# A change to a kernel

A Trainium2 kernel in raw Bass. Each change is traced through the code before it is run; then its result is given, and at the end why.

## The inputs

From the reference program:

~~~python
kernel_name = 'mk_decoder_preln_d1_seqx_r8_4a6620'
~~~

The reference program's inputs, by name, type and shape:

~~~text
x: float32 [16, 128, 128]
ctx_1024: float32 [16, 128, 128]
L0_attn_Wq: float32 [128, 128]
L0_attn_Wk: float32 [128, 128]
L0_attn_Wv: float32 [128, 128]
L0_attn_Wo: float32 [128, 128]
L0_attn_alpha: float32 [1]
L0_xattn_Wq: float32 [128, 128]
L0_xattn_bq: float32 [128]
L0_xattn_Wk: float32 [128, 128]
L0_xattn_bk: float32 [128]
L0_xattn_Wv: float32 [128, 128]
L0_xattn_bv: float32 [128]
L0_xattn_Wo: float32 [128, 128]
L0_xattn_bo: float32 [128]
L0_ffn_w_gate: float32 [384, 128]
L0_ffn_w_up: float32 [384, 128]
L0_ffn_w_down: float32 [128, 384]
~~~

## The kernel

This version passes the check below. Parts that the changes do not touch are left out, as marked.

~~~python
import math
import concourse.bass as bass
from concourse import mybir
from contextlib import ExitStack
fp32 = mybir.dt.float32
bf16 = mybir.dt.bfloat16
ALU = mybir.AluOpType
ACT = mybir.ActivationFunctionType
AX = mybir.AxisListType
B, S, D, H, HD = 16, 128, 128, 16, 8
F = 384
FC = F // 128
GB = 4
NG = B // GB
GT = GB * S
UPB = 4
HPU = H // UPB
NU = B * UPB
UI = 8
RING = 2
VW = 16
PEEL = 2
LAGS = {
    "self": dict(maxima=0, shift=0, exps=2, turn=3, copy_probT=1, pv=4, copy_o=2, turn_out=5, normalise=4, turn_on=7, copy_onT=7, project_out=8, residual=6),
    "cross": dict(maxima=1, shift=1, exps=2, turn=3, copy_probT=4, pv=5, copy_o=6, turn_out=7, normalise=8, turn_on=9, copy_onT=10, project_out=11, residual=12),
}
PARTS = 3
QROWS = PARTS * HD
PROD = PARTS * QROWS
NRM = 2 * PARTS
EPS = 1e-5
MASKED = -1e30
MAGIC = 12582912.0
QMAX = 32767.0
SQRT_HD = float(HD) ** 0.5
PACKS = {
    "early": {"ident": 128, "w_q": 128, "w_qs": 128, "w_k": 128, "w_ks": 128, "w_v": 128, "cos": 128, "sin": 128, "headsum": 32, "alpha": 1},
    "late": {"wx_k": 128, "wx_v": 128, "wx_q": 128, "w_o": 128, "wx_o": 128, "bvB": 128, "boB": 128, "bandf": 128,
             "bq": 1, "bk": 1},
}
def wait(eng, sem, count):
    if isinstance(count, int) and count <= 0:
        return
    eng.wait_ge(sem, count)
def build(nc, a, out):
    rows_self = nc.dram_tensor("rows_self", (B, 2, (2 * PARTS - 1) * HD + NRM, H, S), bf16, kind="Internal").ap()
    rows_cross = nc.dram_tensor("rows_cross", (B, 2, (2 * PARTS - 1) * HD, H, S), bf16, kind="Internal").ap()
    ctx = ExitStack()
    with ctx:
        def sb(name, shape, dt=fp32):
            return ctx.enter_context(nc.sbuf_tensor(name, shape, dt))
        t, sems = {}, []
        def sem(name):
            sems.append(nc.alloc_semaphore(name=name))
            return sems[-1]
        def free_semaphores():
            nc.clear_and_free_semaphores(sems)
            nc.all_engine_barrier()
            sems.clear()
        t["sem"], t["rows_self"], t["rows_cross"] = sem, rows_self, rows_cross
        t["x"] = sb("x_sb", [128, B, D])
        t["v_self"] = sb("v_self", [128, B, D])
        t["v_cross"] = sb("v_cross", [128, B, D])
        t["w_ffn"] = sb("w_ffn", [128, 3, F])
        t["wT"] = sb("wT", [128, 3, FC, 128])
        t["wscale"], t["winv"] = sb("wscale", [128, 3 * F // 32]), sb("winv", [128, 3 * F // 32])
        for pack, columns in PACKS.items():
            t[pack] = sb(pack, [128, sum(columns.values())])
            at = 0
            for n, w in columns.items():
                t[n] = t[pack][:, at:at + w]
                at += w
        for n in ("eps", "magic", "negmagic"):
            t[n] = sb(n + "_sb", [128, 1])
        t["band"] = sb("band_sb", [128, 128], bf16)
        t["identb"] = sb("identb_sb", [128, 128], bf16)
        t["w_qc"], t["headsums"] = sb("w_qc", [128, 256]), sb("headsums", [128, 64])
        for n in ("score_scale", "inv_scale", "nquarter"):
            t[n] = sb(n, [128, 1])
        stages = []
        with ExitStack() as scope:
            t["ps"] = scope.enter_context(nc.psum_tensor("banks", [128, 8, 512], fp32))
            self_attention = attend(nc, t, "self", rows_self, scope)
            with ExitStack() as early:
                prepare(nc, t, a, early)
                first = project(nc, t, ("self", "ctx"), a, early)
            second = project(nc, t, ("xq",), a, scope)
            stages = [first, self_attention, second, attend(nc, t, "cross", rows_cross, scope)]
            block = scope.enter_context(nc.Block())
            @block.sync
            def _(sp):
                for stage in stages:
                    stage["sync"](sp)
            @block.vector
            def _(dve):
                for stage in stages:
                    stage["vector"](dve)
            @block.tensor
            def _(pe):
                for stage in stages:
                    stage["tensor"](pe)
            @block.scalar
            def _(act):
                nc.scalar.preload_act_table_set("natural_log_exp_and_others")
                for stage in stages:
                    stage["scalar"](act)
            @block.gpsimd
            def _(pool):
                for stage in stages:
                    stage["gpsimd"](pool)
        free_semaphores()
        ffn(nc, t, out)
def project(nc, t, kinds, a, ctx):
    front_of = {"self": 1, "xq": 1, "ctx": 0}
    nts = {"self": 2, "ctx": 1, "xq": 1}
    sides_of = {"self": (0, 1), "ctx": (1,), "xq": (0,)}
    rows_of = {"self": t["rows_self"], "ctx": t["rows_cross"], "xq": t["rows_cross"]}
    def sb(name, shape, dt=fp32):
        return ctx.enter_context(nc.sbuf_tensor(f"P{kinds[0]}_{name}", shape, dt))
    def two(name, shape, dt=fp32):
        return {K: [sb(f"{K}_{name}{s}", [128] + [nts[K]] * (shape[0] == "nt") + shape[1:], dt) for s in range(2)] for K in kinds}
    def sems(name, users=("self", "ctx", "xq")):
        return {K: t["sem"](f"P{K}_{name}") for K in kinds if K in users}
    xn = {K: [sb(f"{K}_xn{s}", [128, GB, D]) for s in range(2)] for K in kinds if K != "ctx"}
    xT = two("xT", [1, GT])
    full = two("full", ["nt", GT])
    rest = two("rest", ["nt", GT])
    part = [two(f"part{p}_", ["nt", GT], bf16) for p in range(PARTS)]
    stats, meanvar = sb("stats", [128, GB, 6]), sb("meanvar", [128, GB, 2])
    logvar, rstd, spare = sb("logvar", [128, GB]), sb("rstd", [128, GB]), sb("spare", [128, 1])
    rot = [sb(f"rot{s}", [128, 2, 2, GT]) for s in range(2)] if "self" in kinds else None
    square = sb("square", [128, 2, GT]) if "self" in kinds else None
    nrest = sb("nrest", [64, GT])
    npart = [sb(f"npart{s}", [64, PARTS, GT], bf16) for s in range(2)]
    ps = t["ps"]
    TB, QB, VB, NB, XB = (0, 1, 5, 6, 7) if "self" in kinds else (2, None, None, None, 1)
    normed, valued = ("self", "xq"), ("self", "ctx")
    stat_done, aggr_done, log_done, rstd_done, xn_done = (sems(n, normed) for n in ("stats", "aggr", "log", "rstd", "xn"))
    xT_ready, xT_copied = sems("xT_ready"), sems("xT_copied")
    q_ready, k_ready, v_ready, v_copied = sems("q_ready"), sems("k_ready", ("self",)), sems("v_ready", valued), sems("v_copied", valued)
    rot_q, rot_k, square_done, n_ready, npart_done, nrest_done = \
        (sems(n, ("self",)) for n in ("rot_q", "rot_k", "square", "norms", "npart", "nrest"))
    full_done, rest_done, biased = sems("full"), sems("rest"), sems("biased", ("ctx", "xq"))
    part_done = [sems(f"part{p}") for p in range(PARTS)]
    stored = [sems(f"group{g}_stored") for g in range(NG)]
    copies = {"self": (1, 1, 0), "ctx": (1, 1, 0), "xq": (0, 0, 0)}
    all_stored = {"self": 16 * (2 * PARTS + 2 + 2 * PARTS), "ctx": 16 * (PARTS + 2), "xq": 16 * PARTS}
    t["stored_" + kinds[0]] = [[(stored[g][K], all_stored[K]) for K in kinds] for g in range(NG)]
    def wait_stored(eng, K, g):
        if g >= 2:
            eng.wait_ge(stored[g - 2][K], all_stored[K])
    if "self" in kinds:
        t["banks_free_self"] = ((xT_copied["ctx"], NG), (rot_k["self"], NG), (v_copied["ctx"], NG), (full_done["ctx"], NG),
                                (nrest_done["self"], 2 * NG))
        t["v_ready_self"], t["v_ready_cross"] = (v_copied["self"], NG), (biased["ctx"], NG)
    else:
        t["xq_left_bank"], t["x_biased"] = (full_done["xq"], NG), (biased["xq"], NG)
    items = [(K, g) for g in range(NG) for K in kinds]
    def walk(*stages):
        top = max(lag for lag, _ in stages)
        for j in range(len(items) + top):
            for lag, stage in stages:
                if 0 <= j - lag < len(items):
                    stage(*items[j - lag])
    def bank_turn(K, g):
        users = [k for k in kinds if k != "xq"] or kinds
        n = users.index(K)
        return (users[n - 1], g + 1) if n else (users[-1], g)
    def sync(sp):
        if "ctx" in kinds:
            t["load"](sp)
        def store(K, g):
            rows, sides = rows_of[K], sides_of[K]
            for p in range(PARTS):
                wait(sp, part_done[p][K], g + 1)
                for n, s in enumerate(sides):
                    src = part[p][K][g % 2][:, n, :].rearrange("p (b s) -> p b s", b=GB)
                    for slot in (p, p + PARTS) if s == 1 and copies[K][p] else (p,):
                        sp.dma_start(rows[g * GB:(g + 1) * GB, s, slot * HD:(slot + 1) * HD, :, :].rearrange("b d h s -> (d h) b s"),
                                     src).then_inc(stored[g][K], 16)
            if K == "self":
                wait(sp, npart_done[K], 3 * g + 3)
                for s, r0 in ((0, QROWS), (1, (2 * PARTS - 1) * HD + PARTS)):
                    for r in range(PARTS):
                        sp.dma_start(rows[g * GB:(g + 1) * GB, s, r0 + r, :, :].rearrange("b h s -> h b s"),
                                     npart[g % 2][32 * s:32 * s + H, r, :].rearrange("h (b s) -> h b s", b=GB)).then_inc(stored[g][K], 16)
        walk((0, store))
    def vector(dve):
        if "self" in kinds:
            t["scale"](dve)
        def statistics(K, g):
            if not front_of[K]:
                return
            if K == "self":
                dve.wait_ge(t["x_in"][g], 16)
            else:
                dve.wait_ge(t["residual_self"], GB * (g + 1))
            wait(dve, aggr_done[K], g)
            for b in range(GB):
                last = dve.bn_stats(stats[:, b, :], t["x"][:, g * GB + b, :])
            last.then_inc(stat_done[K], 1)
            wait(dve, stat_done[K], g + 1)
            wait(dve, xn_done[K], g)
            for b in range(GB):
                last = dve.bn_aggr(meanvar[:, b, :], stats[:, b, :])
            last.then_inc(aggr_done[K], 1)
        def normalise(K, g):
            if not front_of[K]:
                return
            wait(dve, rstd_done[K], g + 1)
            wait(dve, xT_ready[K], g - 1)
            for b in range(GB):
                last = dve.tensor_scalar(xn[K][g % 2][:, b, :], t["x"][:, g * GB + b, :], meanvar[:, b, 0:1], rstd[:, b:b + 1],
                                         ALU.subtract, ALU.mult)
            last.then_inc(xn_done[K], 1)
        def rotate(K, g):
            if K != "self":
                return
# ... lines 219 to 221 left out
            for n, (ready, done) in enumerate(((q_ready[K], rot_q[K]), (k_ready[K], rot_k[K]))):
# ... lines 223 to 228 left out
                last.then_inc(done, 1)
        def split(K, g):
            s = g % 2
            wait(dve, rest_done[K], g + 1)
            wait_stored(dve, K, g)
            dve.tensor_copy(part[1][K][s][:, :, :], rest[K][s][:, :, :]).then_inc(part_done[1][K], 1)
        def split_norms(K, g):
            if K != "self":
                return
            s = g % 2
            psn, hi, mid, lo = ps[0:64, NB, :], npart[s][:, 0, :], npart[s][:, 1, :], npart[s][:, 2, :]
            wait(dve, n_ready[K], g + 1)
            wait_stored(dve, K, g)
            wait(dve, npart_done[K], 3 * g)
            dve.tensor_copy(hi, psn).then_inc(npart_done[K], 1)
            dve.wait_ge(npart_done[K], 3 * g + 1)
            dve.tensor_tensor(nrest[:, :], psn, hi, ALU.subtract).then_inc(nrest_done[K], 1)
            dve.wait_ge(nrest_done[K], 2 * g + 1)
            dve.tensor_scalar(nrest[:, :], nrest[:, :], t["nquarter"][0:64, :], None, ALU.add).then_inc(nrest_done[K], 1)
            dve.wait_ge(nrest_done[K], 2 * g + 2)
            dve.tensor_copy(mid, nrest[:, :]).then_inc(npart_done[K], 1)
            dve.wait_ge(npart_done[K], 3 * g + 2)
            dve.tensor_tensor(lo, nrest[:, :], mid, ALU.subtract).then_inc(npart_done[K], 1)
        walk((0, statistics), (2, split), (1, rotate), (0, normalise), (2, split_norms))
        if "self" in kinds:
            t["wait_late"](dve)
            dve.tensor_copy(t["band"][:, :], t["bandf"][:, :]).then_inc(t["band_ready"], 1)
            dve.tensor_copy(t["identb"][:, :], t["ident"][:, :]).then_inc(t["band_ready"], 1)
            t["weight_steps"](dve)
    def tensor(pe):
        def turn(K, g):
            if K == "self" and g == 0:
                pe.wait_ge(t["scaled"], 6)
            if K == "ctx":
                pe.wait_ge(t["ctx_in"][g], 16)
            else:
                wait(pe, xn_done[K], g + 1)
            if K == "xq" and g == 0:
                for done, n in t["banks_free_xq"]:
                    pe.wait_ge(done, n)
            other, n = bank_turn(K, g)
            wait(pe, xT_copied[other], n)
            for b in range(GB):
                src = t["context"][:, g * GB + b, :] if K == "ctx" else xn[K][g % 2][:, b, :]
                last = nc.tensor.transpose(ps[:, TB, b * 128:(b + 1) * 128], src, t["ident"][:, :])
            last.then_inc(xT_ready[K], 1)
        def multiply(K, g):
            x = xT[K][g % 2]
            if K == "ctx" and g == 0:
                t["wait_late"](pe)
            wait(pe, xT_copied[K], g + 1)
            if K == "self":
                for n, (ws, ready, free) in enumerate((((t["w_qc"][:, 0:128], t["w_qc"][:, 128:256]), q_ready[K], rot_q[K]), ((t["w_k"], t["w_ks"]), k_ready[K], rot_k[K]))):
                    wait(pe, free, g)
                    for m, w in enumerate(ws):
                        last = nc.tensor.matmul(ps[:, QB + 2 * n + m, :], w, x[:, :], start=True, stop=True)
                    last.then_inc(ready, 1)
            else:
                wait(pe, full_done[K], g)
                nc.tensor.matmul(ps[:, XB, :], t["wx_k" if K == "ctx" else "wx_q"][:, :], x[:, :],
                                 start=True, stop=True).then_inc(q_ready[K], 1)
            if K != "xq":
                other, n = bank_turn(K, g)
                wait(pe, v_copied[other], n)
                for b in range(GB):
                    last = nc.tensor.matmul(ps[:, VB, b * 128:(b + 1) * 128], x[:, b * 128:(b + 1) * 128],
                                            t["w_v" if K == "self" else "wx_v"][:, :], start=True, stop=True)
                last.then_inc(v_ready[K], 1)
        def norms(K, g):
            if K != "self":
                return
            wait(pe, square_done[K], g + 1)
            wait(pe, nrest_done[K], 2 * g)
            for n in range(2):
                last = nc.tensor.matmul(ps[32 * n:32 * n + 32, NB, :], t["headsums"][:, 32 * n:32 * n + 32], square[:, n, :], start=True, stop=True)
            last.then_inc(n_ready[K], 1)
        walk((1, multiply), (0, turn), (2, norms))
    def scalar(act):
        if "self" in kinds:
            act.wait_ge(t["const_set"], 4)
            act.wait_ge(t["early_in"], 16)
            act.activation(t["score_scale"][:, :], t["alpha"][:, :], ACT.Exp,
                           scale=math.log(SQRT_HD / math.log(1.0 + HD))).then_inc(t["scaled"], 1)
        def deviations(K, g):
            if not front_of[K]:
                return
            wait(act, aggr_done[K], g + 1)
            wait(act, rstd_done[K], g)
            act.activation(logvar[:, :], meanvar[:, :, 1], ACT.Ln, bias=t["eps"][:, :]).then_inc(log_done[K], 1)
            wait(act, log_done[K], g + 1)
            wait(act, xn_done[K], g)
            act.activation(rstd[:, :], logvar[:, :], ACT.Exp, scale=-0.5).then_inc(rstd_done[K], 1)
        def copy_xT(K, g):
            wait(act, xT_ready[K], g + 1)
            wait(act, q_ready[K] if K == "xq" else v_ready[K], g - 1)
            act.activation(xT[K][g % 2][:, :], ps[:, TB, :], ACT.Copy).then_inc(xT_copied[K], 1)
        def copy_v(K, g):
            s = g % 2
            if K != "self":
                if K == "ctx" and g == 0:
                    t["wait_late"](act)
                wait(act, q_ready[K], g + 1)
                wait(act, rest_done[K], g - 1)
                act.activation(full[K][s][:, 0, :], ps[:, XB, :], ACT.Identity,
                               bias=t["bk" if K == "ctx" else "bq"][:, :]).then_inc(full_done[K], 1)
            if K != "xq":
                wait(act, v_ready[K], g + 1)
                act.activation(t["v_self" if K == "self" else "v_cross"][:, g * GB:(g + 1) * GB, :],
                               ps[:, VB, :].rearrange("p (b d) -> p b d", b=GB), ACT.Copy).then_inc(v_copied[K], 1)
        def split(K, g):
            s = g % 2
            wait(act, full_done[K], g + 1)
            wait_stored(act, K, g)
            act.activation(part[0][K][s][:, :, :], full[K][s][:, :, :], ACT.Copy).then_inc(part_done[0][K], 1)
            if K == "self":
                wait(act, n_ready[K], g)
                act.activation(square[:, :, :], full[K][s][:, :, :], ACT.Square).then_inc(square_done[K], 1)
        walk((0, deviations), (2, split), (0, copy_xT), (1, copy_v))
    def gpsimd(pool):
        if "self" in kinds:
            t["constants"](pool)
        def rotated(K, g):
            if K == "self":
                s = g % 2
                wait(pool, rot_q[K], g + 1)
                wait(pool, rot_k[K], g + 1)
                wait(pool, square_done[K], g - 1)
                wait(pool, rest_done[K], g - 1)
                pool.tensor_tensor(full[K][s][:, :, :], rot[s][:, :, 0, :], rot[s][:, :, 1, :], ALU.add).then_inc(full_done[K], 1)
        def bias(K, g):
            if K == "xq":
                wait(pool, xn_done[K], g + 1)
                xg = t["x"][:, g * GB:(g + 1) * GB, :]
                pool.tensor_tensor(xg, xg, t["boB"][:, :].unsqueeze(1).to_broadcast([128, GB, D]), ALU.add).then_inc(biased[K], 1)
            if K == "ctx":
                if g == 0:
                    t["wait_late"](pool)
                wait(pool, v_copied[K], g + 1)
                vg = t["v_cross"][:, g * GB:(g + 1) * GB, :]
                pool.tensor_tensor(vg, vg, t["bvB"][:, :].unsqueeze(1).to_broadcast([128, GB, D]), ALU.add).then_inc(biased[K], 1)
        def split_rest(K, g):
            s = g % 2
            wait(pool, part_done[0][K], g + 1)
            wait(pool, part_done[2][K], g - 1)
            pool.tensor_tensor(rest[K][s][:, :, :], full[K][s][:, :, :], part[0][K][s][:, :, :], ALU.subtract).then_inc(rest_done[K], 1)
        def split_low(K, g):
            s = g % 2
            wait(pool, part_done[1][K], g + 1)
            wait(pool, rest_done[K], g + 1)
            wait_stored(pool, K, g)
            pool.tensor_tensor(part[2][K][s][:, :, :], rest[K][s][:, :, :], part[1][K][s][:, :, :], ALU.subtract).then_inc(part_done[2][K], 1)
        walk((2, split_rest), (1, rotated), (2, split_low), (1, bias))
    return dict(sync=sync, vector=vector, tensor=tensor, scalar=scalar, gpsimd=gpsimd)
def prepare(nc, t, a, ctx):
    sem = t["sem"]
    def sb(name, shape, dt=fp32):
        return ctx.enter_context(nc.sbuf_tensor(name, shape, dt))
    n = 3 * F // 32
    t["context"], ones = sb("context", [128, B, D]), sb("ones", [B, H * S], bf16)
    wabs, wscale, winv = sb("wabs", [128, n]), t["wscale"], t["winv"]
    blocks = t["w_ffn"][:, :, :].rearrange("p m (b e) -> p (m b) e", e=32)
    flat = t["w_ffn"][:, :, :].rearrange("p m f -> p (m f)")
    t["band_ready"] = sem("band_ready")
    t["early_in"], t["late_in"], t["ffn_loaded"] = sem("early_in"), sem("late_in"), sem("ffn_loaded")
    t["x_in"], t["ctx_in"] = ([sem(f"{name}_in{g}") for g in range(NG)] for name in ("x", "ctx"))
    t["const_set"], t["ones_stored"], t["scaled"] = sem("const_set"), sem("ones_stored"), sem("scaled")
    deq, turned, kept = sem("weights_dequantised"), sem("weights_transposed"), sem("weights_copied")
    rows_self = t["rows_self"]
    def load(sp):
        def tokens(name, dst, g, done):
            sp.dma_start(dst[:, g * GB:(g + 1) * GB, :], a[name][g * GB:(g + 1) * GB, :, :].rearrange("b s d -> s b d")).then_inc(done[g], 16)
        tokens("x", t["x"], 0, t["x_in"])
        sp.dma_start(t["early"][:, :], a["early"]).then_inc(t["early_in"], 16)
        tokens("ctx", t["context"], 0, t["ctx_in"])
        tokens("x", t["x"], 1, t["x_in"])
        sp.dma_start(t["late"][:, :], a["late"]).then_inc(t["late_in"], 16)
        for g in range(1, NG):
            tokens("ctx", t["context"], g, t["ctx_in"])
            if g + 1 < NG:
                tokens("x", t["x"], g + 1, t["x_in"])
        for c, name in enumerate(("w_gate", "w_up")):
            sp.dma_start(t["w_ffn"][:, c, :].rearrange("p (c i) -> p c i", c=FC),
                         a[name].rearrange("(c p) i -> p c i", p=128)).then_inc(t["ffn_loaded"], 16)
        sp.dma_start(t["w_ffn"][:, 2, :], a["w_down"]).then_inc(t["ffn_loaded"], 16)
        sp.wait_ge(t["const_set"], 4)
        for s, r in ((0, QROWS + PARTS), (1, (2 * PARTS - 1) * HD)):
            for row in range(r, r + PARTS):
                sp.dma_start(rows_self[:, s, row, :, :].rearrange("b h s -> b (h s)"), ones[:, :]).then_inc(t["ones_stored"], 16)
    def wait_late(eng):
        eng.wait_ge(t["late_in"], 16)
    def scale(dve):
        c, scaled = t["score_scale"][:, :], t["scaled"]
        dve.wait_ge(scaled, 1)
        dve.reciprocal(t["inv_scale"][:, :], c).then_inc(scaled, 1)
        dve.tensor_scalar(t["w_qc"][:, :], t["early"][:, 128:384], c, None, ALU.mult).then_inc(scaled, 1)
        dve.tensor_scalar(t["nquarter"][:, :], c, -EPS / 4, None, ALU.mult).then_inc(scaled, 1)
        dve.wait_ge(scaled, 4)
        dve.tensor_scalar(t["headsums"][:, 0:32], t["headsum"], t["inv_scale"][:, :], None, ALU.mult).then_inc(scaled, 1)
        dve.tensor_scalar(t["headsums"][:, 32:64], t["headsum"], c, None, ALU.mult).then_inc(scaled, 1)
    def constants(pool):
        pool.memset(t["eps"][:, :], EPS).then_inc(t["const_set"], 1)
        pool.memset(t["magic"][:, :], MAGIC).then_inc(t["const_set"], 1)
        pool.memset(t["negmagic"][:, :], -MAGIC).then_inc(t["const_set"], 1)
        pool.memset(ones[:, :], 1.0).then_inc(t["const_set"], 1)
    def weight_steps(dve):
        dve.wait_ge(t["ffn_loaded"], 48)
        dve.tensor_reduce(wabs[:, :], blocks, AX.X, ALU.max, apply_absolute_value=True).then_inc(deq, 1)
        dve.wait_ge(deq, 1)
        dve.tensor_scalar(wscale[:, :], wabs[:, :], 1.0 / 7.0, 1e-12, ALU.mult, ALU.max).then_inc(deq, 1)
        dve.wait_ge(deq, 2)
        dve.reciprocal(winv[:, :], wscale[:, :]).then_inc(deq, 1)
    def dequantise(pool):
        pool.wait_ge(deq, 3)
        pool.tensor_tensor(blocks, blocks, winv[:, :].unsqueeze(2).to_broadcast([128, n, 32]), ALU.mult).then_inc(deq, 1)
        pool.wait_ge(deq, 4)
        pool.tensor_scalar(flat, flat, 1.0, MAGIC, ALU.mult, ALU.add).then_inc(deq, 1)
        pool.wait_ge(deq, 5)
        pool.tensor_scalar(flat, flat, -MAGIC, 1.0, ALU.add, ALU.mult).then_inc(deq, 1)
        pool.wait_ge(deq, 6)
        pool.tensor_tensor(blocks, blocks, wscale[:, :].unsqueeze(2).to_broadcast([128, n, 32]), ALU.mult).then_inc(deq, 1)
    def turn_weights(pe):
        pe.wait_ge(deq, 7)
        for m in range(3):
            for c in range(FC):
                last = nc.tensor.transpose(t["ps"][:, 1 + m, c * 128:(c + 1) * 128], t["w_ffn"][:, m, c * 128:(c + 1) * 128], t["ident"][:, :])
            last.then_inc(turned, 1)
    def copy_weights(act):
        for m in range(3):
            act.wait_ge(turned, m + 1)
            act.activation(t["wT"][:, m, :, :], t["ps"][:, 1 + m, 0:F].rearrange("p (c o) -> p c o", c=FC), ACT.Copy).then_inc(kept, 1)
    t.update(load=load, weight_steps=weight_steps, wait_late=wait_late, scale=scale, constants=constants, dequantise=dequantise, turn_weights=turn_weights,
             copy_weights=copy_weights)
def attend(nc, t, kind, rows, ctx):
    selfk = kind == "self"
    LAG = LAGS[kind]
    KR = PROD + NRM if selfk else PROD
    nrow = (2 * PARTS - 1) * HD
    def sb(name, shape, dt=fp32):
        return ctx.enter_context(nc.sbuf_tensor(f"{kind}A_{name}", shape, dt))
    def bank(n, parts, width):
        return t["ps"][:, n, :].rearrange("p (a b) -> p a b", a=parts, b=width)
    def sem(name, used=True):
        return t["sem"](f"{kind}A_{name}") if used else None
# ... lines 472 to 491 left out
    v_init, vaug_ready, o_init = sem("v_init"), sem("vaug_ready"), sem("o_init", selfk)
    qk_ready, d_ready = sem("qk_ready"), sem("d_ready", selfk)
    sq_done, ln_done, r_done = (sem(n, selfk) for n in ("square_done", "log_done", "recip_done"))
    mul_done, score_done = sem("mul_done", selfk), sem("score_done", selfk)
    max_done, sub_done, exp_done = sem("max_done"), sem("sub_done"), sem("exp_done")
    pt_ready, pt_copied, pv_done = sem("probT_ready"), sem("probT_copied"), sem("pv_done")
    o_copied, ot_ready, rden_done, on_done = sem("o_copied"), sem("o_transposed"), sem("rden_done"), sem("on_done")
    ont_ready, ont_copied, y_ready, res_done = sem("onT_ready"), sem("onT_copied"), sem("y_ready"), sem("res_done")
    per_batch = 6 * 16
    if selfk:
        t["residual_self"] = res_done
        t["banks_free_xq"] = ((ln_done, NU), (sq_done, NU))
        t["banks_free_cross"] = ((pt_copied, NU), (o_copied, B), (on_done, B), (res_done, B))
    def exists(i, k):
        return not isinstance(i, int) or 0 <= UI * i + k < NU
    def walk(eng, step):
        for i in range(PEEL):
            for u in range(UI):
                step(i, u)
        with eng.Fori(PEEL, NU // UI) as i:
            for u in range(UI):
                step(i, u)
        for u in range(max(LAG.values())):
            step(NU // UI, u)
    def sync(sp):
        def load(i, s):
            b = 2 * i + s
            wait(sp, qk_ready, UPB * (b - 1))
            if selfk:
                wait(sp, d_ready, UPB * (b - 1))
            for r in range(PARTS):
                extra = NRM if selfk and r == PARTS - 1 else 0
                q0 = r * QROWS
                sp.dma_start(qrows[s][q0:q0 + QROWS + extra, :, :],
                             rows[b, 0, 0:QROWS + extra, :, :]).then_inc(rows_in[s], 16)
                sp.dma_start(krows[s][q0:q0 + QROWS + extra, :, :],
                             rows[b, 1, r * HD:r * HD + QROWS + extra, :, :]).then_inc(rows_in[s], 16)
        groups = t["stored_" + ("self" if selfk else "xq")]
        if selfk:
            sp.wait_ge(t["ones_stored"], 32 * PARTS)
        else:
            for group in t["stored_self"]:
                for done, n in group:
                    sp.wait_ge(done, n)
        for done, n in groups[0]:
            sp.wait_ge(done, n)
        for s in range(2):
            load(0, s)
        for group in groups[1:]:
            for done, n in group:
                sp.wait_ge(done, n)
        with sp.Fori(1, B // 2) as i:
            for s in range(2):
                load(i, s)
    def tensor(pe):
        def scores(i, k):
            if not exists(i, k):
# ... lines 549 to 554 left out
            else:
                wait(pe, sub_done, n - 1)
                nc.tensor.matmul(p_qk[k % 2][:, :, :], t["identb"][:, :], t["band"][:, :].unsqueeze(1).to_broadcast([128, HPU, S]),
                                 start=True, stop=False)
            for j in range(HPU):
                h = g * HPU + j
                last = nc.tensor.matmul(p_qk[k % 2][:, j, :], qrows[s][0:PROD, h, :], krows[s][0:PROD, h, :],
                                        start=selfk, stop=selfk or j == HPU - 1)
            last.then_inc(qk_ready, 1)
            if selfk:
                wait(pe, ln_done, n)
                for j in range(HPU):
                    h = g * HPU + j
                    last = nc.tensor.matmul(p_d[:, j, :], qrows[s][:, h, :], krows[s][:, h, :], start=True, stop=True)
                last.then_inc(d_ready, 1)
        def turn(i, k):
            if not exists(i, k):
                return
            n = UI * i + k
            wait(pe, exp_done, n + 1)
            wait(pe, pt_copied, n - 1)
            for j in range(HPU):
                last = nc.tensor.transpose(p_pt[k % 2][:, j, :], prob[k % RING][:, j, :], t["ident"][:, :])
            last.then_inc(pt_ready, 1)
        def pv(i, k):
# ... lines 580 to 588 left out
            for j in range(HPU):
                last = nc.tensor.matmul(p_o[32 * j:32 * j + VW, g, :], vaug[s][:, g * HPU + j, :], probT[k % 2][:, j, :],
                                        start=True, stop=True)
            last.then_inc(pv_done, 1)
        def turn_out(i, k):
            if k % UPB != UPB - 1 or not exists(i, k):
                return
            b = 2 * i + k // UPB
            wait(pe, o_copied, b + 1)
            wait(pe, on_done, b)
            for g in range(UPB):
                last = nc.tensor.transpose(p_x[:, 4 * g:4 * g + 4, :].rearrange("p h e -> p (h e)"), oT[:, g, :], t["ident"][:, :])
            last.then_inc(ot_ready, 1)
        def turn_on(i, k):
            if k % UPB != UPB - 1 or not exists(i, k):
                return
            b = 2 * i + k // UPB
            wait(pe, on_done, b + 1)
            wait(pe, res_done, b)
            nc.tensor.transpose(p_y[:, 0, :], on[:, :, :].rearrange("p h d -> p (h d)"), t["ident"][:, :]).then_inc(ont_ready, 1)
        def project_out(i, k):
            if k % UPB != UPB - 1 or not exists(i, k):
                return
            b = 2 * i + k // UPB
            wait(pe, ont_copied, b + 1)
            nc.tensor.matmul(p_y[:, 1, :], onT[:, :], t["w_o" if selfk else "wx_o"][:, :], start=True, stop=True).then_inc(y_ready, 1)
        def step(i, u):
            scores(i, u)
            pv(i, u - LAG["pv"])
            turn(i, u - LAG["turn"])
            turn_out(i, u - LAG["turn_out"])
            turn_on(i, u - LAG["turn_on"])
            project_out(i, u - LAG["project_out"])
        for done, n in t["banks_free_" + kind]:
            pe.wait_ge(done, n)
        if not selfk:
            pe.wait_ge(*t["xq_left_bank"])
            pe.wait_ge(t["band_ready"], 2)
        walk(pe, step)
        if not selfk:
            for done in (sub_done, pt_copied):
                pe.wait_ge(done, NU)
            t["turn_weights"](pe)
    def scalar(act):
        def reciprocals(i, k):
            if not exists(i, k):
                return
            n = UI * i + k
            wait(act, d_ready, n + 1)
            wait(act, r_done, n + 1 - RING)
            act.activation(logd[k % RING][:, :, :], p_d[:, :, :], ACT.Ln, scale=-2.0).then_inc(ln_done, 1)
            wait(act, qk_ready, n + 1)
            wait(act, mul_done, n + 1 - RING)
            act.activation(square[k % RING][:, :, :], p_qk[k % 2][:, :, :], ACT.Square).then_inc(sq_done, 1)
            wait(act, ln_done, n + 1)
            act.activation(recd[k % RING][:, :, :], logd[k % RING][:, :, :], ACT.Exp, scale=-1.0).then_inc(r_done, 1)
        def exps(i, k):
            if not exists(i, k):
                return
            n = UI * i + k
            wait(act, sub_done, n + 1)
            wait(act, pt_ready, n + 1 - RING)
            act.activation(prob[k % RING][:, :, :], shifted[k % RING][:, :, :], ACT.Exp, scale=1.0 if selfk else 1.0 / SQRT_HD).then_inc(exp_done, 1)
        def copy_probT(i, k):
            if not exists(i, k):
                return
            n = UI * i + k
            wait(act, pt_ready, n + 1)
            wait(act, pv_done, n - 1)
            act.activation(probT[k % 2][:, :, :], p_pt[k % 2][:, :, :], ACT.Copy).then_inc(pt_copied, 1)
        def copy_o(i, k):
            if k % UPB != UPB - 1 or not exists(i, k):
                return
            b = 2 * i + k // UPB
            wait(act, pv_done, UI * i + k + 1)
            wait(act, ot_ready, b)
            act.activation(oT[:, :, :], p_o[:, :, :], ACT.Copy).then_inc(o_copied, 1)
        def copy_onT(i, k):
            if k % UPB != UPB - 1 or not exists(i, k):
                return
            b = 2 * i + k // UPB
            wait(act, ont_ready, b + 1)
            wait(act, y_ready, b)
            act.activation(onT[:, :], p_y[:, 0, :], ACT.Copy).then_inc(ont_copied, 1)
        def step(i, u):
            if not selfk:
                copy_o(i, u - LAG["copy_o"])
            if selfk:
                reciprocals(i, u)
            exps(i, u - LAG["exps"])
            if not selfk:
                copy_probT(i, u - LAG["copy_probT"])
            copy_onT(i, u - LAG["copy_onT"])
        walk(act, step)
        if not selfk:
            t["copy_weights"](act)
    def gpsimd(pool):
        for s in range(2):
            pool.memset(vaug[s][:, :, :], 0.0).then_inc(v_init, 1)
            pool.wait_ge(v_init, 2 * s + 1)
            pool.memset(vaug[s][:, :, HD:HD + 1], 1.0).then_inc(v_init, 1)
        pool.wait_ge(v_init, 4)
        def step(i, k):
            if not exists(i, k):
                return
            n, b, s = UI * i + k, 2 * i + k // UPB, (k // UPB) % 2
            if k % UPB == 0:
                pool.wait_ge(v_init, 4)
                wait(pool, pv_done, n - UPB)
                pool.tensor_copy(vaug[s][:, :, 0:HD], t["v_self" if selfk else "v_cross"][:, b, :].rearrange("p (h d) -> p h d", h=H))\
                    .then_inc(vaug_ready, 1)
            if not selfk:
                if isinstance(n, int) and n == UPB:
                    t["dequantise"](pool)
                return
            wait(pool, sq_done, n + 1)
            wait(pool, r_done, n + 1)
            wait(pool, sub_done, n + 1 - RING)
            pool.tensor_tensor(score[k % RING][:, :, :], square[k % RING][:, :, :], recd[k % RING][:, :, :], ALU.mult).then_inc(mul_done, 1)
            pool.wait_ge(v_init, 4)
            wait(pool, mul_done, n + 1)
            pool.affine_select(out=score[k % RING][:, :, :], in_=score[k % RING][:, :, :], compare_op=ALU.is_ge, fill=MASKED,
                               base=0, pattern=[[0, HPU], [-1, S]], channel_multiplier=1).then_inc(score_done, 1)
        pool.wait_ge(*t["v_ready_" + kind])
        walk(pool, step)
    def vector(dve):
        if selfk:
            for done, n in t["banks_free_self"]:
# ... lines 717 to 720 left out
        def maxima(i, k):
            if not exists(i, k):
                return
            wait(dve, ready, UI * i + k + 1)
            wait(dve, sub_done, UI * i + k + 1 - RING)
            dve.tensor_reduce(rowmax[k % RING][:, :], src[k % len(src)][:, :, :], AX.X, ALU.max).then_inc(max_done, 1)
        def shift(i, k):
            if not exists(i, k):
                return
            n = UI * i + k
            wait(dve, max_done, n + 1)
            wait(dve, exp_done, n + 1 - RING)
            dve.tensor_tensor(shifted[k % RING][:, :, :], src[k % len(src)][:, :, :],
                              rowmax[k % RING][:, :].unsqueeze(2).to_broadcast([128, HPU, S]), ALU.subtract).then_inc(sub_done, 1)
        def copy_probT(i, k):
            if not exists(i, k):
                return
            n = UI * i + k
            wait(dve, pt_ready, n + 1)
            wait(dve, pv_done, n - 1)
            dve.tensor_copy(probT[k % 2][:, :, :], p_pt[k % 2][:, :, :]).then_inc(pt_copied, 1)
        def copy_o(i, k):
            if k % UPB != UPB - 1 or not exists(i, k):
                return
            b = 2 * i + k // UPB
            wait(dve, pv_done, UI * i + k + 1)
            wait(dve, ot_ready, b)
            dve.tensor_copy(oT[:, :, :], p_o[:, :, :]).then_inc(o_copied, 1)
        def normalise(i, k):
            if k % UPB != UPB - 1 or not exists(i, k):
                return
            b = 2 * i + k // UPB
            wait(dve, ot_ready, b + 1)
            wait(dve, on_done, b)
            dve.reciprocal(rden[:, :], p_x[:, :, HD]).then_inc(rden_done, 1)
            wait(dve, rden_done, b + 1)
            wait(dve, ont_ready, b)
            dve.tensor_tensor(on[:, :, :], p_x[:, :, 0:HD], rden[:, :].unsqueeze(2).to_broadcast([128, H, HD]),
                              ALU.mult).then_inc(on_done, 1)
        def residual(i, k):
            if k % UPB != UPB - 1 or not exists(i, k):
                return
            b = 2 * i + k // UPB
            if not selfk and isinstance(b, int) and b == 0:
                dve.wait_ge(*t["x_biased"])
            wait(dve, y_ready, b + 1)
            dve.tensor_tensor(t["x"][:, b, :], p_y[:, 1, :], t["x"][:, b, :], ALU.add).then_inc(res_done, 1)
        def step(i, u):
            maxima(i, u - LAG["maxima"])
            shift(i, u - LAG["shift"])
            if selfk:
                copy_probT(i, u - LAG["copy_probT"])
                copy_o(i, u - LAG["copy_o"])
            normalise(i, u - LAG["normalise"])
            residual(i, u - LAG["residual"])
        walk(dve, step)
    return dict(sync=sync, vector=vector, tensor=tensor, scalar=scalar, gpsimd=gpsimd)
def ffn(nc, t, out):
    TG, NTG = 512, B * S // 512
    TS = 4
    with ExitStack() as ctx:
        def sb(name, shape, dt=fp32):
            return ctx.enter_context(nc.sbuf_tensor(f"F_{name}", shape, dt))
        def sem(name):
            return t["sem"](f"F_{name}")
# ... lines 786 to 801 left out
        ps = ctx.enter_context(nc.psum_tensor("F_ps", [128, 8, 512], fp32))
        RED = 7
        HB = 4
        NORM, GATE, UP, GS, OUT = range(5)
# ... lines 806 to 808 left out
        row = [sem(f"rowmax{n}") for n in range(5)]
        top = [sem(f"allmax{n}") for n in range(5)]
        bc = [sem(f"max_broadcast{n}") for n in range(5)]
        sc = [sem(f"scales{n}") for n in range(5)]
# ... lines 813 to 822 left out
        block = ctx.enter_context(nc.Block())
        @block.gpsimd
        def _(pool):
            pool.memset(ones[:, :], 1.0).then_inc(const_set, 1)
            pool.memset(two16[:, :], 2.0 ** -16).then_inc(const_set, 1)
            pool.wait_ge(sc[UP], 3)
            for c in range(FC):
                pool.tensor_scalar(raw["up"][:, c, :], raw["up"][:, c, :], mul[:, UP:UP + 1], MAGIC, ALU.mult, ALU.add).then_inc(up_q, 1)
                pool.wait_ge(up_q, c + 1)
                pool.tensor_scalar(raw["up"][:, c, :], raw["up"][:, c, :], -MAGIC, 1.0, ALU.add, ALU.mult).then_inc(up_int, 1)
        @block.sync
        def _(sp):
            for k in range(B // TS):
                sp.wait_ge(y_done, k + 1)
                sp.dma_start(out[k * TS:(k + 1) * TS, :, :].rearrange("b s d -> s b d"), y[:, k * TS:(k + 1) * TS, :]).then_inc(y_stored, 16)
            sp.wait_ge(y_stored, 16 * (B // TS))
        @block.tensor
        def _(pe):
            def across(n):
                pe.wait_ge(col[n], 1)
                nc.tensor.transpose(ps[0:1, RED, 0:128], colmax[:, n:n + 1], t["ident"][:, :]).then_inc(row[n], 1)
                pe.wait_ge(top[n], 1)
                nc.tensor.matmul(ps[:, RED, 128:129], ones[:, :], allmax[:, n:n + 1], start=True, stop=True).then_inc(bc[n], 1)
            pe.wait_ge(const_set, 2)
            across(NORM)
            pe.wait_ge(hq, 1)
            for b in range(B):
                last = nc.tensor.transpose(ps[:, b // 4, (b % 4) * 128:(b % 4) * 128 + 128], h[:, b, :], t["ident"][:, :])
                if b % 4 == 3:
                    last.then_inc(hTp, 1)
            k = 0
            for m, name in enumerate(("gate", "up")):
                for c in range(FC):
                    for g in range(NTG):
                        if k < HB:
                            pe.wait_ge(hTc, NTG)
                        else:
                            pe.wait_ge(mm_copied, k - HB + 1)
                        nc.tensor.matmul(ps[:, k % HB, :], t["wT"][:, m, c, :], hT[:, g * TG:(g + 1) * TG],
                                         start=True, stop=True).then_inc(mm_done, 1)
                        k += 1
                if name == "up":
                    across(GATE)
            across(UP)
            across(GS)
            across(OUT)
            for b in range(B):
                if b % TS == 0:
                    pe.wait_ge(o_int, FC)
                for c in range(FC):
                    last = nc.tensor.matmul(ps[:, b // TS, (b % TS) * 128:(b % TS) * 128 + 128], prod[:, c, b * S:(b + 1) * S],
                                            t["wT"][:, 2, c, :], start=(c == 0), stop=(c == FC - 1))
                if b % TS == TS - 1:
                    last.then_inc(y_ready, 1)
        @block.scalar
        def _(act):
            act.wait_ge(const_set, 2)
            act.wait_ge(ag, 1)
            act.activation(logvar[:, :], meanvar[:, :, 1], ACT.Ln, bias=t["eps"][:, :]).then_inc(lg, 1)
            act.wait_ge(lg, 1)
            act.activation(rstd[:, :], logvar[:, :], ACT.Exp, scale=-0.5).then_inc(rs, 1)
            for g in range(NTG):
                act.wait_ge(hTp, g + 1)
                act.activation(hT[:, g * TG:(g + 1) * TG], ps[:, g, :], ACT.Identity, bias=t["negmagic"][:, :]).then_inc(hTc, 1)
            k = 0
            for name in ("gate", "up"):
                for c in range(FC):
                    for g in range(NTG):
                        act.wait_ge(mm_done, k + 1)
                        act.activation(raw[name][:, c, g * TG:(g + 1) * TG], ps[:, k % HB, :], ACT.Copy).then_inc(mm_copied, 1)
                        k += 1
            for c in range(FC):
                act.wait_ge(g_val, c + 1)
                act.activation(sig[:, c, :], raw["gate"][:, c, :], ACT.Sigmoid).then_inc(sig_done, 1)
        @block.vector
        def _(dve):
            def over_all(n, parts, prev):
                dve.wait_ge(pmax, over_all.count)
                dve.tensor_reduce(colmax[:, n:n + 1], part[:, n, 0:parts], AX.X, ALU.max).then_inc(col[n], 1)
                dve.wait_ge(row[n], 1)
                dve.tensor_reduce(allmax[:, n:n + 1], ps[0:1, RED, 0:128], AX.X, ALU.max).then_inc(top[n], 1)
                dve.wait_ge(bc[n], 1)
                dve.tensor_scalar(step_[:, n:n + 1], ps[:, RED, 128:129], prev if prev is not None else 1.0, 1.0 / QMAX,
                                  ALU.mult, ALU.mult).then_inc(sc[n], 1)
                dve.wait_ge(sc[n], 1)
                dve.tensor_scalar(step_[:, n:n + 1], step_[:, n:n + 1], 1e-12, None, ALU.max).then_inc(sc[n], 1)
                dve.wait_ge(sc[n], 2)
                dve.reciprocal(inv[:, n:n + 1], step_[:, n:n + 1]).then_inc(rc[n], 1)
# ... lines 911 to 915 left out
            def partial(n, i, src, axis=AX.X):
                dve.tensor_reduce(part[:, n, i:i + 1], src, axis, ALU.max, apply_absolute_value=True).then_inc(pmax, 1)
                over_all.count += 1
            xs = t["x"]
# ... lines 920 to 978 left out
def _layouts(x):
# ... lines 980 to 988 left out
    f = np.ascontiguousarray
    r = {k_: np.asarray(v) for k_, v in x.items()}
    parts = {
        "x": r["x"], "ctx": r["ctx_1024"],
# ... lines 993 to 1004 left out
    }
    for pack, columns in PACKS.items():
        parts[pack] = np.concatenate([parts.pop(n) for n in columns], axis=1)
    return parts
def kernel(**inputs):
# ... lines 1010 to 1014 left out
    for name, v in _layouts(inputs).items():
        v = np.ascontiguousarray(v)
        arrays[f"in_{name}"] = v
        aps[name] = nc.dram_tensor(f"in_{name}", v.shape, mybir.dt.from_np(v.dtype), kind="ExternalInput").ap()
    out = nc.dram_tensor("out_dram", (B, S, D), fp32, kind="ExternalOutput").ap()
# ... lines 1020 to 1023 left out
~~~

## The check

Each version is built for the chip and then run in the instruction-level simulator with its race detector on. The run must end, and the outputs must be finite and agree with the reference within bounds. A version can fail by a data race, a semaphore race, a deadlock, NaN or inf, wrong values, a read of memory that it has not written, or a refusal by the build. The simulator fills memory that was never written with NaN and refuses most reads of bytes that still belong to an earlier tile. The race detector takes semaphore waits and drains, with what follows from them, as order. Queue order serves between TensorE's matmuls and transposes, except in the row-tile case below; on another engine it does not order a compute instruction's write after an earlier compute instruction's read, whatever the distance. It also counts as data races, when nothing orders them, two engines on one PSUM bank and 32-partition quadrant, reads included; two matmuls from different row tiles of one tiling mode into one bank and quadrant; and two Pool instructions in which different Q7 cores both read or both write the same 16 partitions, the cores being counted from each operand's start partition. A wait on an engine's compute instruction covers its earlier compute instructions. Most reads of SBUF or PSUM bytes last written under another tensor's name are refused, padding included.

## Change 1, to the kernel above

~~~diff
--- before.py
+++ after.py
@@ -17,6 +17,7 @@
 HPU = H // UPB
 NU = B * UPB
 UI = 8
+XQ_START = (2, 4, 6)
 RING = 2
 VW = 16
 PEEL = 2
@@ -77,7 +78,6 @@
         t["w_qc"], t["headsums"] = sb("w_qc", [128, 256]), sb("headsums", [128, 64])
         for n in ("score_scale", "inv_scale", "nquarter"):
             t[n] = sb(n, [128, 1])
-        stages = []
         with ExitStack() as scope:
             t["ps"] = scope.enter_context(nc.psum_tensor("banks", [128, 8, 512], fp32))
             self_attention = attend(nc, t, "self", rows_self, scope)
@@ -85,29 +85,47 @@
                 prepare(nc, t, a, early)
                 first = project(nc, t, ("self", "ctx"), a, early)
             second = project(nc, t, ("xq",), a, scope)
-            stages = [first, self_attention, second, attend(nc, t, "cross", rows_cross, scope)]
+            cross_attention = attend(nc, t, "cross", rows_cross, scope)
+            def meanwhile(eng, u):
+                if u in XQ_START:
+                    n = XQ_START.index(u)
+                    work = {nc.vector: second["vector"], nc.tensor: second["tensor"], nc.scalar: second["scalar"],
+                            nc.gpsimd: second["gpsimd"]}
+                    work[eng](eng, range(n, n + 1))
+            t["meanwhile"] = meanwhile
+            xq_rest = range(len(XQ_START), NG + 2)
             block = scope.enter_context(nc.Block())
             @block.sync
             def _(sp):
-                for stage in stages:
-                    stage["sync"](sp)
+                first["sync"](sp)
+                self_attention["sync"](sp)
+                second["sync"](sp)
+                cross_attention["sync"](sp)
             @block.vector
             def _(dve):
-                for stage in stages:
-                    stage["vector"](dve)
+                first["vector"](dve)
+                self_attention["vector"](dve)
+                second["vector"](dve, xq_rest)
+                cross_attention["vector"](dve)
             @block.tensor
             def _(pe):
-                for stage in stages:
-                    stage["tensor"](pe)
+                first["tensor"](pe)
+                self_attention["tensor"](pe)
+                second["tensor"](pe, xq_rest)
+                cross_attention["tensor"](pe)
             @block.scalar
             def _(act):
                 nc.scalar.preload_act_table_set("natural_log_exp_and_others")
-                for stage in stages:
-                    stage["scalar"](act)
+                first["scalar"](act)
+                self_attention["scalar"](act)
+                second["scalar"](act, xq_rest)
+                cross_attention["scalar"](act)
             @block.gpsimd
             def _(pool):
-                for stage in stages:
-                    stage["gpsimd"](pool)
+                first["gpsimd"](pool)
+                self_attention["gpsimd"](pool)
+                second["gpsimd"](pool, xq_rest)
+                cross_attention["gpsimd"](pool)
         free_semaphores()
         ffn(nc, t, out)
 def project(nc, t, kinds, a, ctx):
@@ -156,9 +174,9 @@
     else:
         t["xq_left_bank"], t["x_biased"] = (full_done["xq"], NG), (biased["xq"], NG)
     items = [(K, g) for g in range(NG) for K in kinds]
-    def walk(*stages):
-        top = max(lag for lag, _ in stages)
-        for j in range(len(items) + top):
+    steps_in_all = range(len(items) + 2)
+    def walk(steps, *stages):
+        for j in steps:
             for lag, stage in stages:
                 if 0 <= j - lag < len(items):
                     stage(*items[j - lag])
@@ -166,7 +184,7 @@
         users = [k for k in kinds if k != "xq"] or kinds
         n = users.index(K)
         return (users[n - 1], g + 1) if n else (users[-1], g)
-    def sync(sp):
+    def sync(sp, steps=steps_in_all):
         if "ctx" in kinds:
             t["load"](sp)
         def store(K, g):
@@ -184,8 +202,8 @@
                     for r in range(PARTS):
                         sp.dma_start(rows[g * GB:(g + 1) * GB, s, r0 + r, :, :].rearrange("b h s -> h b s"),
                                      npart[g % 2][32 * s:32 * s + H, r, :].rearrange("h (b s) -> h b s", b=GB)).then_inc(stored[g][K], 16)
-        walk((0, store))
-    def vector(dve):
+        walk(steps, (0, store))
+    def vector(dve, steps=steps_in_all):
         if "self" in kinds:
             t["scale"](dve)
         def statistics(K, g):
@@ -249,13 +267,13 @@
             dve.tensor_copy(mid, nrest[:, :]).then_inc(npart_done[K], 1)
             dve.wait_ge(npart_done[K], 3 * g + 2)
             dve.tensor_tensor(lo, nrest[:, :], mid, ALU.subtract).then_inc(npart_done[K], 1)
-        walk((0, statistics), (2, split), (1, rotate), (0, normalise), (2, split_norms))
+        walk(steps, (0, statistics), (2, split), (1, rotate), (0, normalise), (2, split_norms))
         if "self" in kinds:
             t["wait_late"](dve)
             dve.tensor_copy(t["band"][:, :], t["bandf"][:, :]).then_inc(t["band_ready"], 1)
             dve.tensor_copy(t["identb"][:, :], t["ident"][:, :]).then_inc(t["band_ready"], 1)
             t["weight_steps"](dve)
-    def tensor(pe):
+    def tensor(pe, steps=steps_in_all):
         def turn(K, g):
             if K == "self" and g == 0:
                 pe.wait_ge(t["scaled"], 6)
@@ -302,8 +320,8 @@
             for n in range(2):
                 last = nc.tensor.matmul(ps[32 * n:32 * n + 32, NB, :], t["headsums"][:, 32 * n:32 * n + 32], square[:, n, :], start=True, stop=True)
             last.then_inc(n_ready[K], 1)
-        walk((1, multiply), (0, turn), (2, norms))
-    def scalar(act):
+        walk(steps, (1, multiply), (0, turn), (2, norms))
+    def scalar(act, steps=steps_in_all):
         if "self" in kinds:
             act.wait_ge(t["const_set"], 4)
             act.wait_ge(t["early_in"], 16)
@@ -343,8 +361,8 @@
             if K == "self":
                 wait(act, n_ready[K], g)
                 act.activation(square[:, :, :], full[K][s][:, :, :], ACT.Square).then_inc(square_done[K], 1)
-        walk((0, deviations), (2, split), (0, copy_xT), (1, copy_v))
-    def gpsimd(pool):
+        walk(steps, (0, deviations), (2, split), (0, copy_xT), (1, copy_v))
+    def gpsimd(pool, steps=steps_in_all):
         if "self" in kinds:
             t["constants"](pool)
         def rotated(K, g):
@@ -377,7 +395,7 @@
             wait(pool, rest_done[K], g + 1)
             wait_stored(pool, K, g)
             pool.tensor_tensor(part[2][K][s][:, :, :], rest[K][s][:, :, :], part[1][K][s][:, :, :], ALU.subtract).then_inc(part_done[2][K], 1)
-        walk((2, split_rest), (1, rotated), (2, split_low), (1, bias))
+        walk(steps, (2, split_rest), (1, rotated), (2, split_low), (1, bias))
     return dict(sync=sync, vector=vector, tensor=tensor, scalar=scalar, gpsimd=gpsimd)
 def prepare(nc, t, a, ctx):
     sem = t["sem"]
@@ -513,6 +531,8 @@
                 step(i, u)
         for u in range(max(LAG.values())):
             step(NU // UI, u)
+            if selfk:
+                t["meanwhile"](eng, u)
     def sync(sp):
         def load(i, s):
             b = 2 * i + s
~~~

### Trace

1. The hunks, in order.
- A new constant `XQ_START = (2, 4, 6)`.
- `stages = []` goes. `meanwhile(eng, u)` maps the engine to one of the `second` functions and calls it with `range(n, n+1)`, where n is 0, 1, 2 at u = 2, 4, 6.
- `xq_rest = range(3, 6)`. Each engine now runs first, self, the xq remainder and cross; sync keeps its order.
- `project`'s `walk` takes explicit steps, with default `range(len(items) + 2)`. All five engine functions get a `steps` parameter.
- `attend`'s `walk` calls `t["meanwhile"](eng, u)` in the self tail, after `step(NU // UI, u)`.
- No buffer, shape or semaphore is new. PSUM banks 2 (`TB`) and 1 (`XB`) of xq are now used during the self tail.

2. Step coverage. For xq, `items` has 4 entries, so the steps are 0..5. `meanwhile` gives 0, 1, 2 and `xq_rest` gives 3, 4, 5, so each step runs once. The self tail has `max(LAG.values())` = 8 passes, so u = 2, 4, 6 all occur. For `first`, 8 items give steps 0..9; sync's lag 0 had 8 steps before, and `0 <= j - lag < len(items)` drops the extra two. Coverage is right.

3. Names and keys. `t["meanwhile"]` is set before the block bodies run, and only `selfk` calls it. `second` exists by then. `work[eng]` needs the block's engine argument to be the same object as `nc.vector` and its peers. The printed lines mix `pe.wait_ge` with `nc.tensor.matmul` on one queue, which fits that; no printed line contradicts it.

4. Do banks 1 and 2 still hold self data? The bank assignment is among the left-out lines. `turn("xq", 0)` waits on `t["banks_free_xq"]`, that is `ln_done` and `sq_done` at NU = 64. Those are incremented in `reciprocals` at lag 0, whose last unit, 63, runs at i=7, u=7 on ScalarE, before the tail. These waits cover the readers of `p_d` and `p_qk`, so they can be met. Whether banks 1 and 2 are exactly those cannot be read here.

5. Data in `x`. `statistics("xq", g)` waits on `residual_self` ≥ 4(g+1). Steps 0, 1, 2 need 4, 8, 12 residuals; those come before the last two, which fall in the tail. Step 3 needs 16 and comes after the tail. Bias on Pool waits on `xn_done` for its group. The addresses and counts agree.

6. The tail on each engine, with i = 8, so unit n = 64 + k and only negative k exists. VectorE runs `copy_probT` lag 1, `copy_o` lag 2, `normalise` lag 4, `residual` lag 6:
- u=0: `copy_probT` k=-1, unit 63, waits `pt_ready` ≥ 64.
- u=1: `copy_o` k=-1 (k % 4 = 3), b = 16 - 1 = 15, waits `pv_done` ≥ 8·8 - 1 + 1 = 64 and `ot_ready` ≥ 15. Then `residual` k=-5, b=14, waits `y_ready` ≥ 15.
- u=2: nothing of its own, then xq step 0: `statistics(0)` and `normalise(0)`, which increments `xn_done["xq"]` to 1.
- u=3: `normalise` b=15. u=4: xq step 1. u=5: `residual` b=15. u=6: xq step 2.

7. TensorE runs `pv` lag 4, `turn` lag 3, `turn_out` lag 5, `turn_on` lag 7, `project_out` lag 8:
- u=0: `pv` 60, `turn` 61, `turn_out` b=14.
- u=1: `pv` 61, `turn` 62.
- u=2: `pv` 62 (`pv_done` = 63), `turn` 63 (`pt_ready` = 64), `turn_on` b=14, then xq step 0.
- u=3: `pv` 63 (`pv_done` = 64), `project_out` b=14 (`y_ready` = 15).
- u=4: `turn_out` b=15, xq step 1.

8. What does TensorE's xq step 0 wait for? The call is `walk(steps, (1, multiply), (0, turn), (2, norms))` with j = 0, so only `turn("xq", 0)` runs. It executes `wait(pe, xn_done[K], g + 1)`, that is `xn_done["xq"]` ≥ 1. The only increment is `last.then_inc(xn_done[K], 1)` in VectorE's `normalise`, which VectorE reaches at its own u=2.

9. Can VectorE reach its u=2? Its u=1 comes first in its stream and waits on `pv_done` ≥ 64. The only source of increment 64 is `last.then_inc(pv_done, 1)` for unit 63, at TensorE's u=3. That lies behind the `xn_done` wait of TensorE's u=2. So:
- TensorE u=2 waits for VectorE u=2;
- VectorE u=1 waits for TensorE u=3.
Each wait stands ahead, in its own stream, of what the other needs. Could the 64 come from elsewhere? Lines of `pv` are left out, but the increment printed is one per unit, and 63 units precede u=3. `pv_done` therefore stops at 63.

10. Does a reorder rescue it? A semaphore wait blocks the sequencer's own stream. The Trainium skill's TensorE page says that queue only pulls LDWEIGHTS ahead of matmuls in flight and keeps matmuls in program order; VectorE is strict FIFO. No instruction passes the blocked wait.

11. A second cycle stands in the same place: VectorE's u=1 `residual` b=14 needs `y_ready` ≥ 15, from TensorE's u=3 `project_out` b=14. Even with `copy_o` out of the way, it would hold VectorE before its xq step 0.

12. Was this ordering safe before the change? There TensorE finished all eight tail passes, including `pv` 63 and `project_out` 15, before `turn("xq", 0)`. The engines' lags let VectorE run two passes ahead of TensorE in index: `copy_o` at lag 2 against `pv` at lag 4. The same u therefore does not mean the same moment on the two engines.

13. The rest, briefly. ScalarE's u=2 runs `copy_onT` b=14, waiting `ont_ready` ≥ 15, which TensorE's u=2 issues before the stuck wait. Then `deviations(0)` waits `aggr_done` ≥ 1, which never comes. Pool's u=2 does nothing for xq, since its lags are 1 and 2; at u=4 `bias(0)` waits `xn_done` ≥ 1 and also stalls.

14. Weighing. The cycle of steps 8 and 9 is fixed by program order and counts, so it is met on every schedule. The bank question of step 4 lies behind it, since the first xq transpose never issues. Ahead of it is only the small doubt about the dictionary key in step 3. The forecast is a deadlock in the self-attention tail, between TensorE's wait on `xn_done` and VectorE's wait on `pv_done`.

Verdict before the run: it deadlocks (chance of passing: 3 in 100).

### Result

The version deadlocked.

~~~text
DeadlockException: Deadlock detected!
simulate(): machine quiescent with 10 timeline(s) still parked — deadlock:
  Core 0: DVE waits for PE, PE waits for DVE.
  The program has branches, so an instruction said to be still to come may never run.
  Core 0: DVE is stuck at I-869 (EventSemaphore, just before kernel.py:768): selfA_pv_done (Sem117) is 63 and must be >= 64. PE I-1957 (Matmult, kernel.py:610) would add 1, but comes 8 instructions after I-1948, where PE is stuck.
  Core 0: PE is stuck at I-1948 (EventSemaphore, just before kernel.py:291): Pxq_xn (Sem189) is 0 and must be >= 1. DVE I-887 (TensorScalarPtr, kernel.py:231) would add 1, but comes 14 instructions after I-869, where DVE is stuck; 3 more instructions would add to it.
  Core 0: ACT is stuck at I-2958 (Activation, kernel.py:335): Pxq_aggr (Sem186) is 0 and must be >= 1. DVE I-882 (BNStatsAggregate, kernel.py:223) would add 1, but comes 10 instructions after I-869, where DVE is stuck; 3 more instructions would add to it.
  Core 0: SP is stuck at I-263 (DMACopy, kernel.py:197): Pxq_part0 (Sem196) is 0 and must be >= 1. ACT I-2983 (Activation, kernel.py:360) would add 1, but comes 15 instructions after I-295
~~~

## Trying a fix

Steps 8 and 9 found it: DVE's `selfA_pv_done` stands at 63 of 64, PE's `Pxq_xn` at 0 of 1. PE must start later than DVE: after u=3 for step 0, and after u=7 for step 2, since DVE's u=5 residual needs `project_out` 15.

~~~diff
--- before.py
+++ after.py
@@ -19,4 +19,5 @@
 UI = 8
 XQ_START = (2, 4, 6)
+XQ_START_PE = (4, 6, 7)
 RING = 2
 VW = 16
@@ -88,6 +89,7 @@
             cross_attention = attend(nc, t, "cross", rows_cross, scope)
             def meanwhile(eng, u):
-                if u in XQ_START:
-                    n = XQ_START.index(u)
+                start = XQ_START_PE if eng == nc.tensor else XQ_START
+                if u in start:
+                    n = start.index(u)
                     work = {nc.vector: second["vector"], nc.tensor: second["tensor"], nc.scalar: second["scalar"],
                             nc.gpsimd: second["gpsimd"]}
~~~

PE now issues `pv` 63 and `project_out` 14 before xq step 0, and `project_out` 15 before step 2, so DVE reaches each `xn_done`. ScalarE's steps 0 and 1 may wait for PE at u=4 and u=6; its `copy_onT` 15 needs only PE's u=6 and precedes its step 2. Bank use remains the risk: banks 1 and 2 are likely `p_qk` and `p_d`, covered by the waits at 64. No buffer is added, so a pass is likely. Chance of passing: 90 in 100.

The patched version passed the check.

The run confirms that later TensorE passes end the deadlock, on the simulator alone, since the patched version was not run on a chip. It is a cure: the circular wait is gone and xq stays in the tail, though TensorE's step 2 now follows its last self pass. "PE must start later than DVE: after u=3" holds only while VectorE keeps its passes; xq step 0 ahead of VectorE's `copy_o` would also serve for step 0, but not for step 2, whose cycle runs through `project_out` 15. The forecast's banks are a guess at left-out lines.

## Why change 1 failed

The rule comes from the code and the message: a wait holds everything behind it in its engine's stream, so inserted work must keep the order in which the engines feed each other. Before the change, TensorE reached xq after all its tail passes, so no self result lay behind an xq wait. A chip would hang too: the Trainium skill's page on debugging hangs names unsatisfiable semaphore waits as a cause.

The trace in hindsight. The forecast was right, and steps 8 and 9 decided it. Step 13's stall of ScalarE on `aggr_done` is also in the message. One statement is false: step 12 has VectorE two passes ahead of TensorE, but its `copy_o` at u=1 needs the `pv` of TensorE's u=3, so in pass index VectorE trails by two; the conclusion there, that the same u is not the same moment, stands.

Step 3's doubt about the engine keys is settled, since TensorE reached the xq wait. Step 4 rested on a left-out bank assignment; the failing run never got that far, but the patched version, which runs xq in the tail, met no bank conflict. Step 9 leaned partly on the left-out lines of `pv`; the message's 63 supports its count. The second cycle of step 11 is broken in the patched version, because TensorE issues `project_out` for batch 14 at u=3, before its xq step 0 at u=4.

To carry over. When work is inserted into the drain passes of a software pipeline whose engines run at different lags, list, per engine, the waits ahead of each insertion point, and check that no producer's insertion sits behind a wait whose increment, directly or through another engine, comes only after the consumer's own insertion.
